# A change to a kernel

A Trainium2 kernel in raw Bass. Each change is traced through the code before it is run; then its result is given, and at the end why.

## The inputs

The reference program's inputs, by name, type and shape:

~~~text
x: float32 [3125, 128]
src: int32 [103125]
dst: int32 [103125]
edge_attr_64: float32 [103125, 64]
L0_gnn_W1: float32 [128, 128]
L0_gnn_b1: float32 [128]
L0_gnn_W2: float32 [128, 128]
L0_gnn_b2: float32 [128]
L1_gnn_W_in: float32 [128, 128]
L1_gnn_b_in: float32 [128]
L1_gnn_W_out: float32 [128, 128]
L1_gnn_b_out: float32 [128]
L1_gnn_w_ih: float32 [384, 256]
L1_gnn_w_hh: float32 [384, 128]
L1_gnn_b_ih: float32 [384]
L1_gnn_b_hh: float32 [384]
L2_gnn_u: float32 [64, 64]
L2_gnn_w1: float32 [256, 256]
L2_gnn_b1: float32 [256]
L2_gnn_w2: float32 [256, 256]
L2_gnn_b2: float32 [256]
L2_gnn_w3: float32 [256, 128]
L2_gnn_b3: float32 [128]
L3_gnn_Ws0: float32 [128, 256]
L3_gnn_Wn0: float32 [128, 256]
L3_gnn_b0: float32 [256]
L3_gnn_Ws1: float32 [256, 128]
L3_gnn_Wn1: float32 [256, 128]
L3_gnn_b1: float32 [128]
~~~

## The kernel

This version passes the check below. Parts that the changes do not touch are left out, as marked.

~~~python
from contextlib import ExitStack
import concourse.bass as bass
from concourse import mybir
F32 = mybir.dt.float32
F32R = mybir.dt.float32r
BF16 = mybir.dt.bfloat16
FP16 = mybir.dt.float16
U8 = mybir.dt.uint8
I32 = mybir.dt.int32
ALU = mybir.AluOpType
ACT = mybir.ActivationFunctionType
AX = mybir.AxisListType
N = 3125
E = 103125
D = 128
DE = 64
LO, HI = 125, 25
# ... lines 18 to 25 left out
QL = 126
NQ = 5
Q_AT = (0, QL, 2 * QL, 3 * QL, NBK + 1 - QL)
# ... lines 29 to 44 left out
NP = CH * NC
# ... lines 46 to 51 left out
INDEX_BANKS = ((0, QL), (QL, NS))
# ... lines 53 to 57 left out
FLAG_FROM = 13
# ... lines 59 to 62 left out
assert LO * HI == N and HI % 2 == 1 and PAIRED + LO == N and EPP * LO == E and GP * GE == EPP and NBK * BW == N and Q_AT[3] + QL >= Q_AT[4] and Q_AT[4] % 2 == 0 and QL % 2 == 0 and NE * EW == N and NGP * EB - 3 == NE
def gnn_program(nc, x, src, dst, edge_attr, p, out):
    with ExitStack() as ctx:
# ... lines 66 to 72 left out
        eaT = sb("eaT", [D, NP], F32)
        rowb = sb("rowb", [D, NP], F32)
        wa = sb("wa", [D, HI * D], F32)
        wb = sb("wb", [D, HI * D], F32)
# ... lines 77 to 87 left out
        mean_w = sb("mean_w", [D, 1], F32)
        cols = sb("cols", [D, 32], F32)
# ... lines 90 to 105 left out
        bank = [ctx.enter_context(nc.psum_tensor(f"bank{i}", [128, 512], F32)) for i in range(8)]
# ... lines 107 to 110 left out
        before = free[:, 0:GP * NS * 2].bitcast(BF16).rearrange("p (g b) -> p g b", g=GP)
# ... lines 112 to 118 left out
        picked = free_all[:QL, at_free + 20000:at_free + 20000 + NQ * QL * 4].bitcast(F32)
        first_edge = free_all[:QL, at_free + 23000:at_free + 23000 + NQ * 4].bitcast(F32)
        lists_i = wa[:QL, 0:NQ * 2 * SLOTS].bitcast(I32)
        list_at = 1800
        half_i = eaT[:QL, list_at - 2 * SLOTS:list_at - SLOTS].bitcast(I32)
        src_odd = eaT[:QL, list_at - SLOTS:list_at]
        hi_i = eaT[:QL, list_at:list_at + SLOTS].bitcast(I32)
        dst_25 = eaT[:QL, list_at + SLOTS:list_at + 2 * SLOTS]
        list_bf = eaT[:QL, list_at + 2 * SLOTS:list_at + 4 * SLOTS].bitcast(BF16).rearrange("p (q k s) -> p q k s", q=2, k=2)
        edge_at = list_at + 4 * SLOTS
        starts_f = eaT[0:1, edge_at:edge_at + NE + 1]
        ends_f = eaT[0:1, edge_at + 128:edge_at + 128 + NE + 1]
# ... lines 131 to 160 left out
        one_bf = wb[:, 6 * TE * DE:6 * TE * DE + 1].bitcast(BF16)[:, 0:1]
        upper = [a[:, :].bitcast(BF16).rearrange("p (w h) -> p w h", h=2) for a in oh_dst_row]
        ea_in = [a[:, r * TE * DE:(r + 1) * TE * DE].rearrange("p (j f) -> p j f", j=TE)
                 for a, n in ((wb, 6), (rowb[:, 2 * nd:], RE - 6)) for r in range(n)]
# ... lines 165 to 170 left out
        l2w1a = wl3[0:DE, 256:512]
        l2w1b = wl3[DE:2 * DE, 256 + D:512]
        l2w1u = wl3[0:DE, 512:768]
        l2w3 = wl3[:, 768:1024].rearrange("p (k n) -> p k n", k=2)
        l2w2 = wl1[:, 3 * D:7 * D].rearrange("p (k n) -> p k n", k=2)
        ws0, wn0 = wl3[:, 0:256], wl3[:, 256:512]
        ws1 = wl3[:, 512:768].rearrange("p (k n) -> p k n", k=2)
        wn1 = wl3[:, 768:1024].rearrange("p (k n) -> p k n", k=2)
        def late(h, a, n):
            return counts_all[:, h, RAW_AT + 4 * a:RAW_AT + 4 * (a + n)].bitcast(F32)
        bias_w = late(22, 0, 2 * D).rearrange("p (k n) -> p k n", k=2)
# ... lines 182 to 188 stand in the diff
        raw_ih = counts_all[:, 19:22, RAW_AT:RAW_AT + 8 * D].bitcast(F32)
        raw_hh = counts_all[:, 19:22, RAW_AT + 8 * D:RAW_AT + 12 * D].bitcast(F32)
        raw = [late(18, 0, D), late(18, D, D)] + [late(19 + w // 2, w % 2 * D, D) for w in range(6)] + [late(19 + g, 2 * D, D) for g in range(3)]
        C_B1, C_B2, C_BIH, C_BHH, C_L2B1, C_L2B2, C_L2B3, C_L3B0, C_L3B1, C_U, C_L2BU = \
            0, 1, 2, 5, 8, 10, 12, 13, 15, 16, 17
        C_BR, C_BZ, C_EPS = 19, 20, 21
        C_BN, C_BF, FOLD_AT = 28, 29, 400
        C_BIN, C_BOUT, C_MIN, C_MOUT, C_MID, C_LOW = 22, 23, 24, 25, 26, 27
        one_hot = stage[:, 0:NP]
        node_no = stage[:, NP:2 * NP]
        g_rows = tmp[:LO, 0, 0:2 * D]
# ... lines 200 to 202 left out
        g_bad = small[:, 6:7]
# ... lines 204 to 206 left out
        g_flag_lists = small[0:1, 4:5].bitcast(I32)
        g_odd = small[:, 5:6]
        g_flag_odd = small[0:1, 7:8].bitcast(I32)
        s = {n: sem(n) for n in (
            "edges_in x_in w_in const_made starts_made idx_made pool_w dve_w "
            "slots_clean list_made list_t list_kept lo_hot key_hot dst_hot unit_made unit_kept ea_made ea_kept deg_in deg_out "
# ... lines 213 to 217 left out
            "flag_lists a_table_made a_key_made a_hot a_used a_kept out_again bias_split ea_twice fold_made fold_kept masks_made l2_b1 l2_b2 bu_made flag_part flag_made "
# ... lines 219 to 302 left out
        def z_group(i, k):
# ... lines 304 to 309 left out
            return wb[:LO, o:o + n * D].rearrange("p (h f) -> p h f", h=n)
# ... lines 311 to 342 left out
        def l2_hidden(st, c, m):
            return tmp[:, 2 * (c % 2) + m, :] if st else wb[:, chunk(2 * (c % 2) + m)]
# ... lines 345 to 358 left out
        def flag_of_lists(eng):
            eng.wait_ge(s["flag_lists"], 2)
            return eng.value_load(g_flag_lists, min_val=0, max_val=1)
# ... lines 362 to 396 left out
        def general_one_hots(dve, k, taken, keep, again=None):
            step = 16 if isinstance(GENERAL[k][0], str) else 32
            with dve.If(taken):
# ... lines 400 to 414 left out
                if again is not None:
                    again()
        def general_products(pe, k, taken, after, again=None):
# ... lines 418 to 431 left out
            with pe.If(taken) if taken is not None else ExitStack():
# ... lines 433 to 440 left out
                if again is not None:
# ... lines 442 to 446 left out
        def _(sp):
# ... lines 448 to 455 left out
            def destinations(e):
                if e == QL // BW + 1:
# ... lines 458 to 479 left out
            sp.wait_ge(s["ea_kept"], -(-sent // (EW * EB)))
            sp.dma_start(deg_row[:, 0:sent], eaT[DE:DE + 1, 0:sent]).then_inc(s["deg_out"], 16)
# ... lines 482 to 486 left out
            with sp.If(flag_of_lists(sp)):
                sp.wait_ge(s["a_kept"], 1)
                sp.dma_start(deg_d.rearrange("(a n) -> a n", a=1), eaT[DE:DE + 1, :]).then_inc(s["deg_again"], 16)
                sp.wait_ge(s["deg_again"], 16)
                degrees_to_tiles(s["deg_again"])
            sp.wait_ge(s["fold_kept"], 3)
            sp.wait_ge(s["bias_split"], 4)
            sp.dma_start(gate_w_d, gate_w).then_inc(s["ws_out"], 16)
            sp.dma_start(eaT[DE:2 * DE, :], eaT[0:DE, :]).then_inc(s["ea_twice"], 16)
# ... lines 496 to 503 left out
            with sp.If(flag_of_odd(sp)):
                sp.wait_ge(s["gates_done"], 4 * NC)
                sp.dma_start(eaT[DE:2 * DE, :], eaT[0:DE, :]).then_inc(s["ea_twice"], 16)
# ... lines 507 to 516 left out
            with sp.If(flag_of(sp)):
                sp.wait_ge(s["g_redo"], R_NODES + 8)
                for k, (g, n) in enumerate(GROUPS):
                    sp.dma_start(rows_of_out(k), wb[:LO, g * D:(g + n) * D]).then_inc(s["out_again"], 16)
                sp.wait_ge(s["out_again"], 16 * NGR)
        @block.gpsimd
        def _(pool):
# ... lines 524 to 532 left out
            nc.gpsimd.memset(mean_w[:, :], 1.0 / D).then_inc(s["const_made"], 1)
            nc.gpsimd.memset(cols[:, C_EPS:C_EPS + 1], EPS).then_inc(s["const_made"], 1)
            nc.gpsimd.memset(g_bad, 0.0)
            nc.gpsimd.memset(ones_bf, 1.0).then_inc(s["const_made"], 1)
            nc.gpsimd.memset(eaT[:, N:NP], 0.0).then_inc(s["pad_made"], 1)
# ... lines 538 to 541 left out
            for a, n in ((0, NQ - 1), (NQ - 1, 1)):
                nc.gpsimd.iota(key_base[:, a:a + n], pattern=[[-QL * BK, n]], base=-Q_AT[a] * BK, channel_multiplier=-BK,
                               allow_small_or_imprecise_dtypes=True)
                nc.gpsimd.iota(past_block[:, a:a + n], pattern=[[QL * BW, n]], base=Q_AT[a] * BW + BW, channel_multiplier=BW,
                               allow_small_or_imprecise_dtypes=True)
                nc.gpsimd.iota(past_two[:, a:a + n], pattern=[[QL * BW, n]], base=Q_AT[a] * BW + 2, channel_multiplier=BW,
# ... lines 548 to 551 left out
            nc.gpsimd.affine_select(out=past_two[:, NQ - 1:NQ], in_=past_two[:, NQ - 1:NQ], compare_op=ALU.is_gt, fill=-1.0, base=last_at - Q_AT[NQ - 1],
# ... lines 553 to 556 left out
            for q in range(NQ):
                pool.wait_ge(s["idx_made"], q + 1)
                for k, ids in enumerate((dst, src)):
                    nc.gpsimd.indirect_dma_start(lists_i[:, (2 * q + k) * SLOTS:(2 * q + k + 1) * SLOTS], None, ids.rearrange("(e a) -> e a", a=1),
                                                 bass.IndirectOffsetOnAxis(list_idx[:QL, q:q + 1], 0)).then_inc(list_in[q], 16)
# ... lines 562 to 564 left out
            for k, c in enumerate((C_BIN, C_BOUT)):
                a = BIAS_AT + PARTS * k
                last = nc.gpsimd.tensor_copy(bias_w[:, k, a:a + PARTS], cols[:, c:c + 1].to_broadcast([D, PARTS]))
# ... lines 568 to 581 left out
        def _(act):
            def col_load(c, ap, n):
                act.dma_start(cols[0:ap.shape[0] // n, c:c + n], ap.rearrange("(k p) -> p k", k=n)).then_inc(s["w_in"], 16)
# ... lines 585 to 597 left out
            act.dma_start(cols[0:DE, C_U:C_U + 1], p["L2_gnn_u"][0:1, :].rearrange("a f -> f a")).then_inc(s["w_in"], 16)
# ... lines 599 to 603 left out
            nc.scalar.activation(small[:, 10:11], mean_w[:, :], ACT.Copy)
            def keep_lists(q):
                a, b = Q_AT[q], Q_AT[q] + QL
                turned = [bank[7][:, :].bitcast(BF16)[:, k * 256:(k + 1) * 256].rearrange("p (j c) -> p j c", j=2) for k in range(2)]
                act.wait_ge(s["list_t"], 2 * q + 2)
                nc.scalar.activation(lo_list[:, a:b, :], turned[0].rearrange("p j c -> p c j")[:, 0:QL, :], ACT.Copy).then_inc(s["list_kept"], 1)
                for m, (j, w) in enumerate(PARTS_KEY):
                    last = nc.scalar.activation(key_list[:, a // 2:b // 2, m, :],
                                                turned[1][:, j, 0:QL].rearrange("p (b j) -> p b j", j=2), ACT.Copy, bias=-float(HI * w))
                if q == NQ - 1:
                    for m in range(2):
                        last = nc.scalar.activation(key_last[:, :, m, :], turned[1][:, 1, last_at - a:QL].rearrange("p (b j) -> p b j", j=2),
                                                    ACT.Copy, bias=-float(HI * m))
                last.then_inc(s["list_kept"], 1)
            def odd_list(e):
                if e == QL // BW + 1:
# ... lines 620 to 628 left out
            def keep_edges(g):
                ne = len(edge_blocks(g))
                act.wait_ge(s["apart_made"], g + 1)
                nc.scalar.activation(eaT[0:DE + 1, EB * g * EW:(EB * g + ne) * EW], bank[5 + g % 2][0:DE + 1, FOLDED_AT:FOLDED_AT + ne * EW], ACT.Copy).then_inc(s["ea_kept"], 1)
# ... lines 633 to 641 left out
            def keep_fold(i):
                if i < 3:
# ... lines 644 to 646 left out
                    if i == 2:
                        nc.scalar.activation(cols[:, C_BF:C_BF + 3], bank[7][:, FOLD_AT:FOLD_AT + 3], ACT.Copy).then_inc(s["fold_kept"], 1)
# ... lines 649 to 651 left out
                if i == 3:
                    nc.scalar.activation(bias_f, bank[7][bias_rows, 0:3 * D], ACT.Copy).then_inc(s["bias_kept"], 1)
                else:
                    g, n = ((0, 4), (4, 2))[i - 4]
                    nc.scalar.activation(wl1[:, (3 + g) * D:(3 + g + n) * D], bank[7][:, 0:n * D], ACT.Copy).then_inc(s["fold_kept"], 1)
# ... lines 657 to 682 left out
            nc.scalar.activation(small[:, 0:1], mean_w[:, :], ACT.Sqrt)
# ... lines 684 to 712 left out
            def deviations(i, part):
                n = n_place(i, part)
                act.wait_ge(s["norm_var"], parts_until(i, part))
                nc.scalar.activation(n["sd"], n["var"], ACT.Sqrt, bias=cols[:LO, C_EPS:C_EPS + 1], scale=1.0 / D).then_inc(s["norm_sd"], 1)
# ... lines 717 to 746 left out
            def hidden_state(c, done):
                nc.scalar.activation(wa[:, chunk(c)], wb[:, chunk(c)], ACT.Relu, bias=cols[:, C_B1:C_B1 + 1]).then_inc(s[done], 1)
# ... lines 749 to 778 left out
            with act.If(taken):
                act.wait_ge(s["g_redo"], R_TILES + 4)
                nc.scalar.activation(n_whole("sd")[:, 0:20], n_whole("var")[:, 0:20], ACT.Sqrt, bias=cols[:LO, C_EPS:C_EPS + 1], scale=1.0 / D).then_inc(s["g_redo"], 1)
# ... lines 782 to 801 left out
            nc.scalar.activation(small[:, 1:2], mean_w[:, :], ACT.Sigmoid)
            for c in range(NC):
# ... lines 804 to 806 left out
                nc.scalar.activation(gate_place(c, 0), bank[0][:, 0:CH], ACT.Sigmoid, bias=cols[:, C_BR:C_BR + 1]).then_inc(s["gate_r"], 1)
                act.wait_ge(s["gates_done"], 4 * c + 2)
                nc.scalar.activation(gate_place(c, 1), bank[1][:, 0:CH], ACT.Sigmoid, bias=cols[:, C_BZ:C_BZ + 1], scale=-1.0).then_inc(s["gate_z"], 1)
# ... lines 810 to 814 left out
                nc.scalar.activation(gate_place(c, 3), gate_place(c, 2), ACT.Tanh, bias=cols[:, C_BN:C_BN + 1]).then_inc(s["gate_n"], 1)
                if c == 5:
                    deviations(1, 0)
            def hidden(st, c):
# ... lines 819 to 822 left out
                for m in range(2):
                    last = nc.scalar.activation(l2_hidden(st, c, m), bank[2 * st + m][:, 0:CH], ACT.Identity, bias=cols[:, bcol + m:bcol + m + 1])
# ... lines 825 to 830 left out
            nc.scalar.activation(small[:, 0:1], mean_w[:, :], ACT.Sqrt)
# ... lines 832 to 860 left out
            for c in range(NC):
                act.wait_ge(s["l3_h"], c + 1)
                for m in range(2):
                    last = nc.scalar.activation((wb, eaT)[m][:, chunk(c)], bank[2 * (c % 2) + m][:, 0:CH], ACT.Relu,
                                                bias=cols[:, C_L3B0 + m:C_L3B0 + m + 1])
# ... lines 866 to 881 left out
            with act.If(taken):
                act.wait_ge(s["g_redo"], R_NODES + 4)
                nc.scalar.activation(n_whole("sd"), n_whole("var"), ACT.Sqrt, bias=cols[:LO, C_EPS:C_EPS + 1], scale=1.0 / D).then_inc(s["g_redo"], 1)
        @block.vector
        def _(dve):
# ... lines 887 to 890 left out
            nc.vector.tensor_scalar(last_dst, g_last, 0.5, 1.0 / BW, ALU.add, ALU.mult).then_inc(s["dve_w"], 1)
            dve.wait_ge(s["dve_w"], landed.next())
            def compare(q0, q1):
                for g in range(GP):
                    nc.vector.tensor_scalar(before[:, g, q0:q1], block_no[:, q0:q1], last_dst[:, g:g + 1], None, ALU.is_gt).then_inc(s["before_made"], 1)
            def list_starts(q):
                b, at_q = (0, 0) if q == 0 else (1, Q_AT[q] - QL)
                nc.vector.scalar_tensor_tensor(picked[:, q * QL:(q + 1) * QL], bank[b][:QL, at_q:at_q + QL], float(GE), ident[:QL, :QL],
                                               ALU.mult, ALU.mult, accum_out=first_edge[:, q:q + 1]).then_inc(s["dve_w"], 1)
                dve.wait_ge(s["dve_w"], landed.next())
                nc.vector.tensor_scalar(list_idx[:QL, q:q + 1], first_edge[:, q:q + 1], float(E - SLOTS), None, ALU.min).then_inc(s["idx_made"], 1)
            def edge_starts(b):
# ... lines 903 to 905 left out
                nc.vector.tensor_scalar(starts_f[:, e0:e1], bank[b][0:1, first:q1 - q0:BW], float(GE), float(E - ECAP), ALU.mult, ALU.min).then_inc(s["dve_w"], 1)
# ... lines 907 to 910 left out
            def make_lists(q):
# ... lines 912 to 914 left out
                nc.vector.tensor_scalar(half_i, l_src, -0.5, 0.5, ALU.add, ALU.mult).then_inc(s["dve_w"], 1)
                nc.vector.tensor_scalar(hi_i, l_src, 0.5 - LO, 0.5 / LO, ALU.add, ALU.mult).then_inc(s["dve_w"], 1)
                nc.vector.tensor_scalar(dst_25, l_dst, float(HI), key_base[:QL, q:q + 1], ALU.mult, ALU.add).then_inc(s["dve_w"], 1)
# ... lines 918 to 921 left out
                nc.vector.scalar_tensor_tensor(dst_25, hi_i, 2.0, dst_25, ALU.mult, ALU.add).then_inc(s["dve_w"], 1)
# ... lines 923 to 927 left out
                nc.vector.scalar_tensor_tensor(src_odd, half_i, -2.0, l_src, ALU.mult, ALU.add).then_inc(s["dve_w"], 1)
                nc.vector.scalar_tensor_tensor(list_bf[:, q % 2, 0, :], hi_i, -float(LO), half_i, ALU.mult, ALU.add).then_inc(s["list_made"], 1)
# ... lines 930 to 938 left out
            nc.vector.tensor_tensor(unsorted, dst_i, dst_next, ALU.is_gt).then_inc(s["dve_w"], 1)
            dve.wait_ge(s["dve_w"], landed.n + 1)
            nc.vector.tensor_reduce(g_bad[:LO, :], unsorted, AX.X, ALU.max).then_inc(s["dve_w"], 1)
# ... lines 942 to 951 left out
            nc.vector.scalar_tensor_tensor(spans[:, 1:NE + 1], ends_f[:, 1:NE + 1], float(GE), starts_f[:, 0:NE], ALU.mult, ALU.subtract).then_inc(s["dve_w"], 1)
# ... lines 953 to 958 left out
            nc.vector.scalar_tensor_tensor(g_bad[0:1, :], g_most[0:1, :], float(ECAP), g_bad[0:1, :], ALU.is_gt, ALU.max).then_inc(s["dve_w"], 1)
            landed.next()
            for g in range(NGP):
                r, n = g % 2, blocks_of(g)
                b0 = g * GB
                dve.wait_ge(s["list_kept"], 2 * min((b0 + n - 1) // QL, NQ - 1) + 2)
# ... lines 965 to 983 left out
                if g == NQ:
                    nc.vector.tensor_tensor(crowded[:QL, :], lists_i.rearrange("p (q s) -> p q s", q=NQ)[:, :, SLOTS - 1], past_block[:QL, :],
                                            ALU.is_lt).then_inc(s["dve_w"], 1)
                    dve.wait_ge(s["dve_w"], landed.next())
                    nc.vector.scalar_tensor_tensor(crowded[:QL, :], list_idx[:QL, :], float(E - SLOTS), crowded[:QL, :], ALU.is_ge, ALU.is_lt).then_inc(s["dve_w"], 1)
                    dve.wait_ge(s["dve_w"], landed.next())
                    nc.vector.tensor_tensor(past_two[:QL, :], lists_i.rearrange("p (q s) -> p q s", q=NQ)[:, :, D], past_two[:QL, :],
                                            ALU.is_lt).then_inc(s["dve_w"], 1)
                    dve.wait_ge(s["dve_w"], landed.next())
                    nc.vector.tensor_tensor(crowded[:QL, :], crowded[:QL, :], past_two[:QL, :], ALU.max).then_inc(s["dve_w"], 1)
                    dve.wait_ge(s["dve_w"], landed.next())
# ... lines 995 to 1003 stand in the diff
                if g >= 2:
                    dve.wait_ge(s["ea_made"], EB * (g - 1))
                r0 = es[0] % RD
                nc.vector.scalar_tensor_tensor(oh_dst[r][:, 0:ne * TE, :],
                                               dst_e[:, r0:r0 + ne, :].rearrange("p e (j a) -> p (e j) a", a=1).to_broadcast([128, ne * TE, EW]), -float(EB * g * EW),
                                               iota_w[:, 0:ne * TE, :],
                                               ALU.add, ALU.is_equal).then_inc(s["dst_hot"], 1)
            bad_lists = flag_of_lists(dve)
            dve.wait_ge(s["ea_made"], NE)
            dve.wait_ge(s["unit_made"], NU)
# ... lines 1014 to 1019 left out
            general_one_hots(dve, 0, bad_lists, lambda c: nc.vector.tensor_copy(eaT[0:DE + 1, chunk(c)], bank[c][0:DE + 1, 0:CH]))
# ... lines 1021 to 1028 left out
            nc.vector.tensor_scalar(g_most[:LO, :], g_most[:LO, :], 120.0, None, ALU.is_gt).then_inc(s["dve_w"], 1)
            landed.next()
            dve.wait_ge(s["dve_w"], landed.next())
            nc.vector.tensor_tensor(g_any[:QL, :], g_most[:QL, :], g_bad[:QL, :], ALU.max).then_inc(s["flag_part"], 1)
            dve.wait_ge(s["sqrt_made"], 1)
            nc.vector.tensor_tensor(dis_col[:, :], dis_col[:, :], dis_tmp[:, :], ALU.mult).then_inc(s["dve_w"], 1)
# ... lines 1035 to 1037 left out
            def scaled_nodes(*groups):
                for g, n in [GROUPS[k] for k in groups]:
                    nc.vector.tensor_tensor(xn[:, g:g + n, :], xn[:, g:g + n, :],
                                            dis_col[:, g:g + n].rearrange("p (h a) -> p h a", a=1).to_broadcast([LO, n, D]),
                                            ALU.mult).then_inc(s["nodes_made"], 1)
            def low_nodes(*groups):
                for i in groups:
                    g, n = GROUPS[i]
                    dve.wait_ge(s["f_hi_made"], i + 1)
                    nc.vector.tensor_tensor(f_lo[:, g:g + n, :], xn[:, g:g + n, :], f_hi[:, g:g + n, :].bitcast(F32),
                                            ALU.subtract).then_inc(s["f_lo_made"], 1)
            scaled_nodes(0)
            dve.wait_ge(s["flag_made"], 1)
            nc.vector.tensor_scalar(g_flag, bank[3][0:1, 0:1], 0.0, None, ALU.is_gt).then_inc(s["flag_made"], 1)
# ... lines 1052 to 1061 left out
            nc.vector.tensor_tensor(dis_rest, dis_col[:, :], dis_part[:, 0, :], ALU.subtract).then_inc(s["dis_split"], 1)
            dve.wait_ge(s["dis_split"], 2)
            nc.vector.tensor_copy(dis_part[:, 1, :], dis_rest).then_inc(s["dis_split"], 1)
            dve.wait_ge(s["dis_split"], 3)
            nc.vector.tensor_tensor(dis_part[:, 2, :], dis_rest, dis_part[:, 1, :], ALU.subtract).then_inc(s["dis_split"], 1)
            dve.wait_ge(s["unit_kept"], NU)
            dve.wait_ge(s["pad_made"], 2)
            conv(0, 0, 0, 0)
            low_nodes(0, 1)
            scaled_nodes(2, 3)
            low_nodes(2)
            conv(0, 0, 0, 2)
            low_nodes(3)
            scaled_nodes(4)
# ... lines 1076 to 1082 stand in the diff
                nc.vector.tensor_reduce(cols[:, C_MID:C_MID + 1], ident[:, BIAS_AT:BIAS_AT + 2 * PARTS].rearrange("p (k n) -> p k n", k=2)[:, :, 1:3], AX.XY, ALU.add)
# ... lines 1084 to 1095 stand in the diff
                    if squared:
                        nc.vector.tensor_tensor(rowb[:, chunk(c)], rowb[:, chunk(c)], rowb[:, chunk(c)], ALU.mult).then_inc(s["rowb_sq"], 1)
                        dve.wait_ge(s["rowb_sq"], c + 1)
                    dve.wait_ge(s["set_d_used"], pair * 6 + (24 * q + 3 * off + 3 + 2))
                    kept = dest(c) if callable(dest) else dest[:, chunk(c)]
                    nc.vector.tensor_tensor(kept, bank[off][:, 0:CH], rowb[:, chunk(c)], ALU.mult).then_inc(s["sum_kept"], 1)
                def body(pair, last):
                    for h in range(2):
                        if first_last or h or not isinstance(pair, int) or pair:
                            conv(q, pair, h, 4)
                        ahead = not (last and h == 1)
                        if ahead:
                            conv(q, pair, h + 1, 0)
                        elif then is not None:
                            conv(then, 0, 0, 0)
                        if early is not None:
# ... lines 1112 to 1115 left out
                        if more is not None:
# ... lines 1117 to 1125 left out
            def lower_halves(i, groups=range(NGR)):
                for k in groups:
                    g, n = GROUPS[k]
                    dve.wait_ge(s["f_hi_made"], i * NGR + k + 1)
                    nc.vector.tensor_tensor(f_lo[:, g:g + n, :], bank[4 + k % 4][:LO, 0:n * D].rearrange("p (h f) -> p h f", h=n),
                                            f_hi[:, g:g + n, :].bitcast(F32), ALU.subtract).then_inc(s["f_lo_made"], 1)
# ... lines 1132 to 1140 left out
            def variances(i, part):
# ... lines 1142 to 1144 left out
                nc.vector.tensor_tensor(n["gap"], even, odd, ALU.subtract)
# ... lines 1146 to 1148 left out
                nc.vector.tensor_tensor(n["gap"], n["gap"], n["gap"], ALU.mult).then_inc(s["dve_w"], 1)
                dve.wait_ge(s["dve_w"], landed.next())
                nc.vector.scalar_tensor_tensor(n["var"], n["gap"], D / 4.0, n["var"], ALU.mult, ALU.add).then_inc(s["norm_var"], 1)
            def scales(i, part):
# ... lines 1153 to 1156 left out
                nc.vector.scalar_tensor_tensor(n["shift"], n["sum"], -0.5, n["scale"], ALU.mult, ALU.mult).then_inc(s["norm_scale"], 1)
            def scaled(i, k):
# ... lines 1159 to 1164 left out
                for h in range(n):
                    last = nc.vector.tensor_scalar(z_group(i, k)[:, h, :], bank[NORM_BANK[i][k]][:LO, h * D:(h + 1) * D],
                                                   p["scale"][:, o + h:o + h + 1], p["shift"][:, o + h:o + h + 1], ALU.mult, ALU.add)
# ... lines 1168 to 1172 left out
            def low_part(i, q, k):
                g, n = GROUPS[k]
                dve.wait_ge(s["f_hi_made"], q * NGR + k + 1)
                nc.vector.tensor_tensor(f_lo[:, g:g + n, :], z_group(i, k), f_hi[:, g:g + n, :].bitcast(F32), ALU.subtract).then_inc(s["f_lo_made"], 1)
            def sum_times_factor(k, dest, again=None):
                general_one_hots(dve, k, taken,
                                 lambda c: nc.vector.tensor_tensor(dest[:, chunk(c)], bank[c][:, 0:CH], rowb[:, chunk(c)], ALU.mult), again)
            def compared(j):
# ... lines 1181 to 1186 left out
                if g is not None:
# ... lines 1188 to 1203 left out
            def all_looked():
# ... lines 1205 to 1213 left out
                nc.vector.tensor_scalar(g_flag_odd, bank[2][0:1, 0:1], 0.0, None, ALU.is_gt).then_inc(s["flag_odd"], 1)
            nc.vector.memset(unlike, 0.0).then_inc(s["dve_w"], 1)
            landed.next()
            nc.vector.tensor_copy(corner, counts[:, HI - 1, PAIRED:N]).then_inc(s["corner_made"], 1)
            dve.wait_ge(s["dve_w"], landed.n)
            def state_times_factor(c, kept, done):
                dve.wait_ge(s[kept], c + 1)
                nc.vector.tensor_tensor(wa[:, chunk(c)], wa[:, chunk(c)], rowb[:, chunk(c)], ALU.mult).then_inc(s[done], 1)
            def states_again():
                nc.vector.tensor_copy(set_buffer(0, 0), counts[:, SETS[0][0]:sum(SETS[0]), chunk(0)])
                for c in range(NC - 1):
                    state_times_factor(c, "fm_again", "fm_again_f")
            def early_states(c):
                look(0, c)
# ... lines 1228 to 1235 stand in the diff
                    state_times_factor(c - 1, "fm_kept", "fm_more")
            flags = []
            neighbour_sum(0, wb, then=1, unrolled=True, early=early_states)
            taken = flags[0]
            dve.wait_ge(s["sum_kept"], NC)
            sum_times_factor(1, wb, states_again)
            lower_halves(1, (0, 1))
            state_times_factor(NC - 1, "fm_kept", "fm_more")
            lower_halves(1, (2, 3))
            conv(1, 0, 0, 2)
            lower_halves(1, (4, 5, 6))
            def with_input(c):
                return nc.vector.scalar_tensor_tensor(wa[:, chunk(c)], wb[:, chunk(c)], cols[:, C_B2:C_B2 + 1], xT[:, chunk(c)], ALU.add, ALU.add)
            def general_with_input(c):
                nc.vector.tensor_tensor(wb[:, chunk(c)], bank[c][:, 0:CH], rowb[:, chunk(c)], ALU.mult).then_inc(s["g_redo"], 1)
# ... lines 1251 to 1267 left out
            def input_added(c):
                nc.vector.scalar_tensor_tensor(wa[:, chunk(c)], tmp[:, 2, :], cols[:, C_B2:C_B2 + 1], xT[:, chunk(c)], ALU.add, ALU.add).then_inc(s["y_made"], 1)
            neighbour_sum(1, lambda c: tmp[:, 2, :], input_added, 2, unrolled=True, early=first_norm)
            general_one_hots(dve, 2, taken, general_with_input)
            with dve.If(taken):
# ... lines 1273 to 1283 left out
                nc.vector.tensor_tensor(gap, even, odd, ALU.subtract)
# ... lines 1285 to 1287 left out
                nc.vector.tensor_tensor(gap, gap, gap, ALU.mult).then_inc(s["g_redo"], 1)
                dve.wait_ge(s["g_redo"], R_TILES + 3)
                nc.vector.scalar_tensor_tensor(var, gap, D / 4.0, var, ALU.mult, ALU.add).then_inc(s["g_redo"], 1)
# ... lines 1291 to 1293 left out
                nc.vector.scalar_tensor_tensor(shift, total, -0.5, scale, ALU.mult, ALU.mult).then_inc(s["g_redo"], 1)
                dve.wait_ge(s["g_redo"], R_TILES + 7)
                for k, (g, n) in enumerate(GROUPS[0:4]):
                    for h in range(n):
                        last = nc.vector.tensor_scalar(z_group(0, k)[:, h, :], bank[NORM_BANK[0][k]][:LO, h * D:(h + 1) * D],
                                                       scale[:, g + h:g + h + 1], shift[:, g + h:g + h + 1], ALU.mult, ALU.add)
# ... lines 1300 to 1321 left out
            dve.wait_ge(s["fold_kept"], 3)
            nc.vector.tensor_tensor(cols[:, C_BR:C_BZ + 1], cols[:, C_BIH:C_BIH + 2], cols[:, C_BHH:C_BHH + 2], ALU.add).then_inc(s["dve_w"], 1)
            nc.vector.tensor_tensor(cols[:, C_BN:C_BN + 1], cols[:, C_BIH + 2:C_BIH + 3], cols[:, C_BF + 2:C_BF + 3], ALU.add)
            dve.wait_ge(s["dve_w"], landed.next())
            nc.vector.tensor_tensor(cols[:, C_BR:C_BZ + 1], cols[:, C_BR:C_BZ + 1], cols[:, C_BF:C_BF + 2], ALU.add).then_inc(s["dve_w"], 1)
            dve.wait_ge(s["dve_w"], landed.next())
            nc.vector.tensor_scalar(cols[:, C_BZ:C_BZ + 1], cols[:, C_BZ:C_BZ + 1], -1.0, None, ALU.mult).then_inc(s["dve_w"], 1)
# ... lines 1329 to 1332 left out
            general_one_hots(dve, 4, odd_kind, lambda c: nc.vector.tensor_copy(wb[:, chunk(c)], bank[c][:, 0:CH]))
            with dve.If(odd_kind):
                dve.wait_ge(s["ea_twice"], 16)
                nc.vector.tensor_scalar(edge_rows, rowb[bias_rows, :], cols[bias_rows, C_MIN:C_MIN + 1], None, ALU.mult).then_inc(s["odd_w"], 1)
                dve.wait_ge(s["odd_w"], 1)
                nc.vector.scalar_tensor_tensor(edge_rows, wb[bias_rows, 0:NP], cols[bias_rows, C_MOUT:C_MOUT + 1], edge_rows, ALU.mult, ALU.add).then_inc(s["odd_w"], 1)
                dve.wait_ge(s["odd_w"], 2)
                nc.vector.tensor_scalar(wb[:, 0:NP], wb[:, 0:NP], 1.0, None, ALU.max).then_inc(s["odd_w"], 1)
                dve.wait_ge(s["odd_w"], 3)
                nc.vector.reciprocal(wb[:, 0:NP], wb[:, 0:NP]).then_inc(s["odd_w"], 1)
                dve.wait_ge(s["odd_w"], 4)
                nc.vector.tensor_scalar(has_edges, edge_rows, 0.0, None, ALU.is_gt)
                nc.vector.tensor_copy(cols[:, C_BN:C_BN + 1], cols[:, C_BIH + 2:C_BIH + 3])
                nc.vector.tensor_tensor(cols[:, C_BR:C_BZ + 1], cols[:, C_BIH:C_BIH + 2], cols[:, C_BHH:C_BHH + 2], ALU.add).then_inc(s["odd_w"], 1)
                dve.wait_ge(s["odd_w"], 5)
                nc.vector.tensor_scalar(cols[:, C_BZ:C_BZ + 1], cols[:, C_BZ:C_BZ + 1], -1.0, None, ALU.mult).then_inc(s["odd_w"], 1)
                dve.wait_ge(s["odd_w"], 6)
            general_one_hots(dve, 5, odd_kind,
                             lambda c: nc.vector.tensor_tensor(wb[:, chunk(c)], bank[c][:, 0:CH], wb[:, chunk(c)], ALU.mult))
            for c in range(NC):
                dve.wait_ge(s["gates_done"], 4 * c + 3)
                dve.wait_ge(s["gate_r"], c + 1)
                nc.vector.scalar_tensor_tensor(gate_place(c, 2), bank[3][:, 0:CH], cols[:, C_BHH + 2:C_BHH + 3], gate_place(c, 0), ALU.add, ALU.mult).then_inc(s["gate_h"], 1)
# ... lines 1356 to 1362 left out
                if c == 5:
                    variances(1, 0)
                    dve.wait_ge(s["l2_bias"], 1)
                    nc.vector.tensor_tensor(cols[:, C_L2BU:C_L2BU + 2], cols[:, C_L2B1:C_L2B1 + 2], bank[7][:, 0:2], ALU.add).then_inc(s["bu_made"], 1)
# ... lines 1367 to 1372 left out
                nc.vector.tensor_tensor(gate_place(c, 0), gate_place(c, 3), xT[:, chunk(c)], ALU.subtract).then_inc(s["dve_w"], 1)
                dve.wait_ge(s["dve_w"], landed.next())
                nc.vector.tensor_tensor(gate_place(c, 0), gate_place(c, 0), gate_place(c, 1), ALU.mult).then_inc(s["dve_w"], 1)
                dve.wait_ge(s["dve_w"], landed.next())
                nc.vector.scalar_tensor_tensor(wa[:, chunk(c)], xT[:, chunk(c)], 2.0, gate_place(c, 0), ALU.mult, ALU.add).then_inc(s["gate_y"], 1)
            def leaky(st, c):
                dve.wait_ge(s[f"l2_b{st + 1}"], c + 1)
                for m in range(2):
                    h = l2_hidden(st, c, m)
                    last = nc.vector.scalar_tensor_tensor(h, h, 0.01, h, ALU.mult, ALU.max)
# ... lines 1383 to 1391 left out
            for c in range(NC):
# ... lines 1393 to 1419 left out
                nc.vector.scalar_tensor_tensor(wa[:, chunk(c)], bank[4][:, 0:CH], cols[:, C_L2B3:C_L2B3 + 1], xT[:, chunk(c)],
# ... lines 1421 to 1441 left out
            def general_with_state(c):
                nc.vector.tensor_tensor(wa[:, chunk(c)], bank[c][:, 0:CH], rowb[:, chunk(c)], ALU.mult).then_inc(s["g_redo"], 1)
                dve.wait_ge(s["g_redo"], R_TILES + 9 + c)
                return nc.vector.tensor_tensor(wa[:, chunk(c)], wa[:, chunk(c)], xT[:, chunk(c)], ALU.add)
            def own_part(c):
                dve.wait_ge(s["l3_y"], c + 1)
                nc.vector.scalar_tensor_tensor(wa[:, chunk(c)], bank[2 + c % 2][:, 0:CH], cols[:, C_L3B1:C_L3B1 + 1], xT[:, chunk(c)],
# ... lines 1449 to 1469 left out
            with dve.If(taken):
                for c in range(NC):
                    dve.wait_ge(s["g_redo"], R_SUMS + NC)
                    nc.vector.scalar_tensor_tensor(wa[:, chunk(c)], bank[c][:, 0:CH], cols[:, C_L3B1:C_L3B1 + 1], wa[:, chunk(c)], ALU.add, ALU.add).then_inc(s["g_redo"], 1)
# ... lines 1474 to 1481 left out
                nc.vector.tensor_tensor(n_whole("gap"), even, odd, ALU.subtract)
# ... lines 1483 to 1485 left out
                nc.vector.tensor_tensor(n_whole("gap"), n_whole("gap"), n_whole("gap"), ALU.mult).then_inc(s["g_redo"], 1)
                dve.wait_ge(s["g_redo"], R_NODES + 3)
                nc.vector.scalar_tensor_tensor(n_whole("var"), n_whole("gap"), D / 4.0, n_whole("var"), ALU.mult, ALU.add).then_inc(s["g_redo"], 1)
# ... lines 1489 to 1491 left out
                nc.vector.scalar_tensor_tensor(n_whole("shift"), n_whole("sum"), -0.5, n_whole("scale"), ALU.mult, ALU.mult).then_inc(s["g_redo"], 1)
                dve.wait_ge(s["g_redo"], R_NODES + 7)
                for k, (g, n) in enumerate(GROUPS):
                    for h in range(n):
                        last = nc.vector.tensor_scalar(wb[:LO, (g + h) * D:(g + h + 1) * D], bank[k][:LO, h * D:(h + 1) * D],
                                                       n_whole("scale")[:, g + h:g + h + 1], n_whole("shift")[:, g + h:g + h + 1], ALU.mult, ALU.add)
                last.then_inc(s["g_redo"], 1)
        @block.tensor
        def _(pe):
            mm = nc.tensor.matmul
# ... lines 1502 to 1504 left out
            for b, (q0, q1) in enumerate(INDEX_BANKS):
                for g in range(GP):
                    pe.wait_ge(s["before_made"], GP * b + g + 1)
                    last = mm(bank[b][:, 0:q1 - q0], ones_bf[:LO, :].to_broadcast([LO, D]), before[:, g, q0:q1], start=g == 0, stop=g == GP - 1)
                last.then_inc(s["before_summed"], 1)
            def transpose_lists(q):
# ... lines 1511 to 1513 left out
                for k in range(2):
                    pe.wait_ge(s["list_made"], 2 * q + k + 1)
                    for j in range(2):
                        last = nc.tensor.transpose(flat[:, (2 * k + j) * 128:(2 * k + j) * 128 + QL], list_bf[:, q % 2, k, j * 128:(j + 1) * 128],
                                                   ident_bf[:QL, :QL])
                    last.then_inc(s["list_t"], 1)
            def fold_quads(g):
                pe.wait_ge(s["apart_kept"], g + 1)
                for k in range(len(edge_blocks(g))):
                    last = mm(bank[5 + g % 2][0:DE + 1, FOLDED_AT + k * EW:FOLDED_AT + (k + 1) * EW], apart[:, g % 2, k, :], fold[:, 0:EW], start=True, stop=True)
                last.then_inc(s["apart_made"], 1)
            xn = wa[:LO, :].rearrange("p (h f) -> p h f", h=HI)
            def x_turned(i):
# ... lines 1527 to 1533 stand in the diff
                    last = nc.tensor.transpose(bank[7][:, h * LO:(h + 1) * LO], xn[:, g + h, :], ident[:LO, :LO])
                last.then_inc(s["xt_made"], 1)
            def x_times_w(i):
                g, n = GROUPS[i]
                if i == 0:
                    pe.wait_ge(s["w_in"], 14 * 16)
                pe.wait_ge(s["xt_kept"], i + 1)
                for h in range(n):
                    last = mm(bank[7][:LO, h * D:(h + 1) * D], xT[:, tile_nodes(g + h)], wt["L0_gnn_W1"], start=True, stop=True)
                last.then_inc(s["xw_made"], 1)
            def fold_step(i):
# ... lines 1545 to 1547 left out
                elif i < 4:
                    pe.wait_ge(s["raw_kept"], i)
                    if i == 3:
                        pe.wait_ge(s["fold_kept"], 1)
                        pe.wait_ge(s["bias_w_made"], 1)
                else:
                    pe.wait_ge(s["bias_kept"], 1)
                    pe.wait_ge(s["fold_kept"], i - 3)
                if i < 3:
                    for k in range(4 if i < 2 else 1):
                        last = nc.tensor.transpose(bank[7][:, k * D:(k + 1) * D], raw[2 + 4 * i + k], ident[:, :])
                    if i == 2:
                        for g in range(3):
                            for k in range(2):
                                last = mm(bank[7][:, FOLD_AT + g:FOLD_AT + g + 1], wt[f"wih{2 * g + k}"], cols[:, C_BIN + k:C_BIN + k + 1], start=(k == 0), stop=(k == 1))
                    last.then_inc(s["raw_t"], 1)
                    return
                if i == 3:
                    for g in range(3):
                        for k in range(2):
                            last = mm(bank[7][:, g * D:(g + 1) * D], bias_w[:, k, :], wt[f"wih{2 * g + k}"], start=(k == 0), stop=(k == 1))
                else:
                    for k in range(4 if i == 4 else 2):
                        w = 4 * (i - 4) + k
                        last = mm(bank[7][:, k * D:(k + 1) * D], raw[w % 2], wt[f"wih{w}"], start=True, stop=True)
                last.then_inc(s["fold_made"], 1)
            transpose_lists(0)
            for g in range(NGP):
# ... lines 1576 to 1578 left out
                for u, (ug, i, n) in enumerate(UNITS):
# ... lines 1580 to 1583 left out
                    for b in range(n):
                        keys = oh_key[r][:, (i + b) // 2, :, :, (i + b) % 2].rearrange("p m k -> p (m k)")
                        mm(bank[u % UB][:, b * BK:(b + 1) * BK], oh_lo[r][:, i + b, :, 0], keys[:, 0:BK], start=True, stop=False)
                        if g == NGP - 1:
                            mm(bank[u % UB][:, b * BK:b * BK + 2 * HI], oh_lo[r][:, i + b, :, 1],
                               oh_last[:, (i + b) // 2, :, :, (i + b) % 2].rearrange("p m k -> p (m k)"), start=False, stop=False)
                        last = mm(bank[u % UB][:, b * BK + 2 * HI:(b + 1) * BK], oh_lo[r][:, i + b, :, 1], keys[:, BK:NK * HI], start=False, stop=True)
# ... lines 1591 to 1594 left out
                if g >= 2:
                    pe.wait_ge(s["ea_kept"], g - 1)
                pe.wait_ge(ea_ready[r], 16 * edges_of_side(g))
                for k, e in enumerate(edge_blocks(g)):
                    for j in range(TE):
                        quad = 32 * (j % 4)
                        at = (k * TE + j) * EW
                        mm(bank[5 + r][quad:quad + 32, k * (DE + 1):k * (DE + 1) + DE], oh_dst_row[r][:, at:at + 32], ea_in[e % RE][:, j, :], start=(j < 4), stop=(j >= 4))
                    for j in range(TE):
                        quad = 32 * (j % 4)
                        at = (k * TE + j) * EW
                        last = mm(bank[5 + r][quad:quad + 32, k * (DE + 1) + DE:(k + 1) * (DE + 1)], upper[r][:, at:at + 32, 1], one_bf, start=(j < 4), stop=(j >= 4))
                    last.then_inc(s["ea_made"], 1)
                if g:
                    fold_quads(g - 1)
                if 0 <= g - FOLD_FROM < FOLD_STEPS:
# ... lines 1611 to 1619 stand in the diff
            fold_quads(NGP - 1)
            pe.wait_ge(s["ea_kept"], NGP)
            for h in range(2 * SENT, HI):
                last = mm(bank[7][:LO, h:h + 1], eaT[DE:DE + 1, tile_nodes(h)], ident[DE:DE + 1, DE:DE + 1], start=True, stop=True)
            last.then_inc(s["deg_turned"], 1)
            pe.wait_ge(s["unit_kept"], NU)
            pe.nop().then_inc(s["g_used"], 1)
            pe.nop().then_inc(s["o_used"], 1)
            pe.nop().then_inc(s["a_used"], 1)
            general_products(pe, 0, bad_lists, [("xt_kept", NGR)])
            pe.wait_ge(s["flag_part"], 2)
            mm(bank[3][0:1, 0:1], g_any[:QL, :], mean_w[:QL, 0:1], start=True, stop=True).then_inc(s["flag_made"], 1)
            taken = flag_of(pe)
            def sum_chunk(q, t, h, between=None, looking=False, middle=None):
                for u, (first, n) in enumerate(SETS):
# ... lines 1635 to 1650 left out
                    if u == 2 and middle is not None:
                        middle(t * 2 + h)
                    if u == 3 and between is not None:
                        between(t * 2 + h)
                    rhs = set_buffer(u, m)
                    for k in range(n):
                        mm(bank[h][:, 0:CH], f_hi[:, first + k, :], rhs[:, k, :], start=(first + k == 0), stop=False)
                        last = mm(bank[h][:, 0:CH], f_lo[:, first + k, :], rhs[:, k, :], start=False, stop=(first + k == HI - 1))
                    last.then_inc(s["set_a_used"] if u % 2 else s["set_d_used"], 1)
            def turned(j):
# ... lines 1661 to 1663 left out
                if look_bank(j) is bank[7] and look_bank(j - 1) is bank[7]:
                    pe.wait_ge(s["unlike_made"], j)
                for i in range(n):
                    of = words[:, HI - 1, (h + i) * LO:(h + i + 1) * LO] if g is None else words[:, 2 * (g + i) + r, h * LO:(h + 1) * LO]
# ... lines 1668 to 1687 left out
            def spread(bnk, parts, n):
                for h in range(n):
                    for k in range(3):
                        last = mm(bnk[:, h * LO:(h + 1) * LO], parts[:, k, h:h + 1].to_broadcast([LO, D]), ident_bf[:LO, :LO], start=(k == 0), stop=(k == 2))
# ... lines 1692 to 1722 left out
            def state_tiles(k):
                g, n = GROUPS[k]
                for h in range(n):
                    last = mm(bank[4 + k % 4][:LO, h * D:(h + 1) * D], wa[:, tile_nodes(g + h)], wt["L0_gnn_W2"], start=True, stop=True)
# ... lines 1727 to 1747 left out
            general_products(pe, 1, taken, [("sum_kept", NC), ("fm_more", NC - 1)], tiles_again)
# ... lines 1749 to 1774 left out
            for c in range(NC):
                if c == NC - 1:
                    pe.wait_ge(s["odd_made"], 1)
                    mm(bank[2][0:1, 0:1], g_odd[:LO, :], mean_w[:LO, 0:1], start=True, stop=True).then_inc(s["flag_odd"], 1)
# ... lines 1779 to 1781 left out
            def input_gates(c, g, two_sums):
                last = mm(bank[g][:, 0:CH], wt[f"wih{2 * g}"], wa[:, chunk(c)], start=True, stop=not two_sums and g == 2)
                if two_sums:
                    mm(bank[g][:, 0:CH], wt[f"wih{2 * g + 1}"], wb[:, chunk(c)], start=False, stop=False)
                if g < 2:
                    last = mm(bank[g][:, 0:CH], wt[f"whh{g}"], xT[:, chunk(c)], start=False, stop=not two_sums)
                if two_sums:
                    last = mm(bank[g][:, 0:CH], bias_bf[:, g * D:(g + 1) * D], has_edges[:, chunk(c)], start=False, stop=True)
                last.then_inc(s["gates_done"], 1)
            def gates(two_sums):
                for c in range(NC):
# ... lines 1793 to 1802 left out
                    mm(bank[3][:, 0:CH], wt["whh2"], xT[:, chunk(c)], start=True, stop=True).then_inc(s["gates_done"], 1)
# ... lines 1804 to 1808 left out
                    if c == 4:
                        pe.wait_ge(s["l2w_in"], 80)
                        for m in range(2):
                            last = mm(bank[7][:, m:m + 1], l2w1u[:, m * D:(m + 1) * D], cols[0:DE, C_U:C_U + 1], start=True, stop=True)
# ... lines 1813 to 1832 left out
            def hidden1(c):
# ... lines 1834 to 1836 left out
                for m in range(2):
                    mm(bank[m][:, 0:CH], l2w1x[:, m * D:(m + 1) * D], xT[:, chunk(c)], start=True, stop=False)
                if c == 0:
                    pe.wait_ge(s["ea_twice"], 16)
                mm(bank[0][:, 0:CH], l2w1a[:, 0:D], eaT[0:DE, chunk(c)], start=False, stop=True)
                mm(bank[1][:, 0:CH], l2w1b, eaT[DE:2 * DE, chunk(c)], start=False, stop=True).then_inc(s["l2_h1"], 1)
            def hidden2(c):
# ... lines 1844 to 1848 left out
                for m in range(2):
                    for k in range(2):
                        last = mm(bank[2 + m][:, 0:CH], l2w2[:, k, m * D:(m + 1) * D], l2_hidden(0, c, k), start=(k == 0), stop=(k == 1))
                last.then_inc(s["l2_h2"], 1)
            def result(c):
# ... lines 1854 to 1856 left out
                for k in range(2):
                    last = mm(bank[4][:, 0:CH], l2w3[:, k, :], l2_hidden(1, c, k), start=(k == 0), stop=(k == 1))
# ... lines 1859 to 1896 left out
            for c in range(NC):
# ... lines 1898 to 1901 left out
                for m in range(2):
                    mm(bank[2 * (c % 2) + m][:, 0:CH], ws0[:, m * D:(m + 1) * D], xT[:, chunk(c)], start=True, stop=False)
                    last = mm(bank[2 * (c % 2) + m][:, 0:CH], wn0[:, m * D:(m + 1) * D], wa[:, chunk(c)], start=False, stop=True)
                last.then_inc(s["l3_h"], 1)
            def hidden_tile(o, n):
                mm(o, wb[:, n], wn1[:, 0, :], start=True, stop=False)
                return mm(o, eaT[:, n], wn1[:, 1, :], start=False, stop=True)
            node_tiles(4, hidden_tile, "l3_hk")
            def own_state(b, c):
                mm(bank[b][:, 0:CH], ws1[:, 0, :], wb[:, chunk(c)], start=True, stop=False)
                return mm(bank[b][:, 0:CH], ws1[:, 1, :], eaT[:, chunk(c)], start=False, stop=True)
# ... lines 1913 to 1954 left out
~~~

## The check

Each version is built for the chip and then run in the instruction-level simulator with its race detector on. The run must end, and the outputs must be finite and agree with the reference within bounds. A version can fail by a data race, a semaphore race, a deadlock, NaN or inf, wrong values, a read of memory that it has not written, or a refusal by the build. The simulator fills memory that was never written with NaN and refuses most reads of bytes that still belong to an earlier tile.

## Change 1, to the kernel above

~~~diff
--- before.py
+++ after.py
@@ -182,7 +182,7 @@
         BIAS_AT, PARTS = 96, 3
         bias_rows = slice(BIAS_AT, BIAS_AT + 2 * PARTS)
         bias_f = eaT[bias_rows, 0:3 * D]
-        bias_part = wb[bias_rows, 14 * D:17 * D].bitcast(BF16)[:, 0:3 * D]
+        bias_part = eaT[bias_rows, 3 * D:6 * D].bitcast(BF16)[:, 0:3 * D]
         bias_bf = wl1[bias_rows, 0:3 * D].bitcast(BF16)[:, 0:3 * D]
         has_edges = eaT[bias_rows, :].bitcast(BF16)[:, 0:NP]
         edge_rows = eaT[bias_rows, :].bitcast(BF16)[:, NP:2 * NP]
@@ -995,9 +995,9 @@
                     nc.vector.tensor_reduce(g_most[:QL, :], crowded[:QL, :], AX.X, ALU.max).then_inc(s["dve_w"], 1)
                     dve.wait_ge(s["dve_w"], landed.next())
                     nc.vector.tensor_tensor(g_bad[:QL, :], g_bad[:QL, :], g_most[:QL, :], ALU.max).then_inc(s["flag_part"], 1)
-                if g == FLAG_FROM + 1:
+                if g == FLAG_FROM + 3:
                     dve.wait_ge(s["flag_lists"], 1)
-                    nc.vector.tensor_scalar(g_flag_lists, bank[5][0:1, 400:401], 0.0, None, ALU.is_gt).then_inc(s["flag_lists"], 1)
+                    nc.vector.tensor_scalar(g_flag_lists, bank[7][0:1, 0:1], 0.0, None, ALU.is_gt).then_inc(s["flag_lists"], 1)
                 es = edge_blocks(g)
                 ne = len(es)
                 dve.wait_ge(dst_ready[g % 3], 16 * sum(len(edge_blocks(i)) for i in range(g % 3, g + 1, 3)))
@@ -1076,7 +1076,7 @@
             low_nodes(4)
             scaled_nodes(5, 6)
             low_nodes(5, 6)
-            def bias_parts():
+            def bias_masks():
                 dve.wait_ge(s["const_made"], 7)
                 for m, a in ((C_MIN, BIAS_AT), (C_MOUT, BIAS_AT + PARTS)):
                     nc.vector.tensor_reduce(cols[:, m:m + 1], ident[:, a:a + PARTS], AX.X, ALU.add)
@@ -1084,12 +1084,13 @@
                 nc.vector.tensor_reduce(cols[:, C_LOW:C_LOW + 1], ident[:, BIAS_AT + 2:BIAS_AT + 2 * PARTS:PARTS], AX.X, ALU.add).then_inc(s["masks_made"], 1)
                 dve.wait_ge(s["bias_kept"], 1)
                 dve.wait_ge(s["masks_made"], 1)
-                mid, low = cols[bias_rows, C_MID:C_MID + 1], cols[bias_rows, C_LOW:C_LOW + 1]
-                for m in (mid, low):
-                    nc.vector.tensor_copy(bias_part, bias_f).then_inc(s["bias_split"], 1)
-                    dve.wait_ge(s["bias_split"], 1 if m is mid else 3)
-                    nc.vector.scalar_tensor_tensor(bias_f if m is mid else bias_bf, bias_part, m, bias_f, ALU.mult, ALU.subtract).then_inc(s["bias_split"], 1)
-                    dve.wait_ge(s["bias_split"], 2 if m is mid else 4)
+            def bias_part_taken(k):
+                m = cols[bias_rows, (C_MID, C_LOW)[k]:(C_MID, C_LOW)[k] + 1]
+                dve.wait_ge(s["bias_split"], 2 * k)
+                nc.vector.tensor_copy(bias_part, bias_f).then_inc(s["bias_split"], 1)
+                dve.wait_ge(s["bias_split"], 2 * k + 1)
+                nc.vector.scalar_tensor_tensor((bias_f, bias_bf)[k], bias_part, m, bias_f, ALU.mult, ALU.subtract).then_inc(s["bias_split"], 1)
+                dve.wait_ge(s["bias_split"], 2 * k + 2)
             def neighbour_sum(q, dest, more=None, then=None, unrolled=False, first_last=True, squared=False, early=None):
                 def keep(pair, off):
                     c = pair * 2 + off
@@ -1228,8 +1229,10 @@
                 if c == 0:
                     dve.wait_ge(s["row_kept"], NGR)
                     dve.wait_ge(s["pads_made"], 2)
-                if c == 1:
-                    bias_parts()
+                if c == 4:
+                    bias_masks()
+                if c in (5, 6):
+                    bias_part_taken(c - 5)
                 if c == 3:
                     flags.append(flag_of(dve))
                 if c:
@@ -1527,7 +1530,7 @@
                 g, n = GROUPS[i]
                 if i == 0:
                     pe.wait_ge(s["x_in"], 16 * (PAIRS + 1))
-                    pe.wait_ge(s["fold_kept"], 3)
+                    pe.wait_ge(s["flag_lists"], 2)
                 else:
                     pe.wait_ge(s["xw_kept"], i)
                 for h in range(n):
@@ -1611,9 +1614,9 @@
                     fold_step(g - FOLD_FROM)
                 if g == FLAG_FROM:
                     pe.wait_ge(s["flag_part"], 1)
-                    pe.wait_ge(s["ea_kept"], g)
-                    mm(bank[5][0:1, 400:401], g_bad[:QL, :], mean_w[:QL, 0:1], start=True, stop=True).then_inc(s["flag_lists"], 1)
-                if g == FLAG_FROM + 2:
+                    pe.wait_ge(s["fold_kept"], 3)
+                    mm(bank[7][0:1, 0:1], g_bad[:QL, :], mean_w[:QL, 0:1], start=True, stop=True).then_inc(s["flag_lists"], 1)
+                if g == FLAG_FROM + 5:
                     bad_lists = flag_of_lists(pe)
                 if 0 <= g - X_STEPS < 2 * NGR:
                     (x_turned, x_times_w)[(g - X_STEPS) % 2]((g - X_STEPS) // 2)
~~~

### Trace

1. The hunks in order.
- H1: `bias_part` moves from `wb[96:102, 1792:2176]` to `eaT[96:102, 384:768]`; its bf16 view of 384 elements covers fp32 columns 384 to 575.
- H2: the VectorE read of the flag moves from g = 14 to g = 16, and from `bank[5][0:1, 400:401]` to `bank[7][0:1, 0:1]`; semaphore `flag_lists`.
- H3: `bias_parts` is renamed `bias_masks`.
- H4: the split loop becomes `bias_part_taken(k)`; semaphore `bias_split`.
- H5: the masks move from c = 1 to c = 4, the two split halves to c = 5 and 6.
- H6: `x_turned(0)` waits on `flag_lists >= 2` in place of `fold_kept >= 3`.
- H7: the flag matmul at g = 13 targets `bank[7]` and waits on `fold_kept >= 3` in place of `ea_kept >= 13`; TensorE's `flag_of_lists` moves from g = 15 to g = 18.

2. H1, overlaps. `bias_f` is columns 0 to 383 of rows 96 to 101, so it is disjoint from `bias_part`. The lists start at `list_at - 2 * SLOTS`. `list_bf` holds 4·SLOTS bf16 as (2, 2, s) and is sliced to j·128 for j < 2, so SLOTS is 256 or more; 256 gives column 1288, past 575. `keep_edges` writes rows 0 to 64 only, and `starts_f` is row 0. Both SBUF inputs of the `scalar_tensor_tensor` start at partition 96. First write is `tensor_copy(bias_part, bias_f)`, then a `bias_split` wait, then the read.

3. H1, later users. `sp.dma_start(eaT[DE:2 * DE, :], eaT[0:DE, :])` overwrites rows 64 to 127, now including `bias_part`. It follows `sp.wait_ge(s["bias_split"], 4)`, the increment of the last reader. `has_edges` and `edge_rows` are written after `dve.wait_ge(s["ea_twice"], 16)`. Both are ordered.

4. H3 to H5, counts. k = 0: wait 0, copy gives 1, wait 1, subtract gives 2, wait 2. k = 1: wait 2, copy 3, wait 3, subtract 4, wait 4. This is the old sequence. Does `early_states` reach c = 6? NP = CH·NC is at least 3125, and eight banks are indexed `bank[c]`; `GROUPS` has seven groups, of four tiles where `x_turned` fills 4·125 columns. With CH at most 512, NC is 7 or 8. `body` handles two chunks per pair, and `if c:` must reach `state_times_factor(NC - 2)` at c = NC − 1, since with `fm_kept` only NC − 1 is called outside. So c runs to at least 6. The call site of `early` is left out. SP's wait on 4 comes later, and the printed consumers of `ea_twice` lie after this sum; no cycle shows.

5. H7, placement of the matmul. Within g, `fold_step(g - FOLD_FROM)` precedes the flag matmul. `keep_fold` handles i = 0 to 5. In the old code `x_turned(0)` waited on `fold_kept >= 3`. For the new wait, fold step 5 must be issued at g ≤ 13, so FOLD_FROM ≤ 8. FOLD_FROM is left out. If it is larger, TensorE waits on its own later matmul.

6. Which keep gives `fold_kept` = 3? Printed increments: i = 2 gives 1 (`cols[:, C_BF:C_BF + 3]`), i = 4 gives 2, i = 5 gives 3. `fold_step` waits `fold_kept >= 1` at i = 3, `i - 3` = 1 at i = 4, 2 at i = 5, which agrees. So 3 marks ScalarE's last fold read of `bank[7][:, 0:256]`, and the flag matmul onto column 0 follows it.

7. Other users of `bank[7]`: `transpose_lists` and `keep_lists`, q = 0 to 4. The fold steps share the bank and come after them in the passing code. VectorE at g = NQ = 5 already reads all five lists. `odd_list` is mostly left out. The degree matmuls into `bank[7][:LO, h:h + 1]` follow the loop, after the x steps.

8. The window between the flag write (g = 13) and its read (VectorE g = 16). The next writer is `x_turned(0)`, at g = X_STEPS, now behind `flag_lists >= 2`, the increment on the VectorE read. That orders the write after the read. Does it imply the removed `fold_kept >= 3`? Read follows `flag_lists >= 1`, from the matmul, which follows `fold_kept >= 3`. It does.

9. Cycle test for H6. VectorE's read at g = 16 comes after its trips up to 15. Trip 15 has `dve.wait_ge(s["ea_made"], EB * 14)`, which needs TensorE's edge groups 0 to 13, done before the flag matmul of g = 13. The early part of trip 16 (left out) makes one-hots in buffer r = g % 2, so it must wait for TensorE's unit use of group 14. TensorE reaches `x_turned(0)` at the end of trip X_STEPS. If X_STEPS ≥ 14, group 14's units precede it and VectorE gets through. If X_STEPS ≤ 13 the outcome differs: at 13, TensorE blocks before group 14, and below 13 it blocks before its own flag matmul. X_STEPS is left out. The 14 x steps need X_STEPS + 13 < NGP. NBK + 1 − QL ≤ 4·126 and NBK·BW = 3125 give NBK = 625 as the fitting value; NGP cannot be formed from it.

10. TensorE's `flag_of_lists` at g = 18. It needs VectorE's read at g = 16, which depends on TensorE's groups up to 14 only. TensorE's trips 16 to 18 need VectorE's one-hots of those trips, which need `ea_made` of EB·(g − 1), earlier groups. No cycle. `bad_lists` is defined only if NGP ≥ 19; with fold steps followed by 14 x steps, NGP is at least about 20.

11. Bank conflict on the read. VectorE reads `bank[7]` quadrant 0 at g = 16. The Trainium skill, PSUM — Partial Sum Buffer, states that two engines on one bank and quadrant collide even for reads. ScalarE's fold reads end before the matmul, and its x keeps follow `xt_made`, which follows the read. Bank 5 loses two accesses. The removed `ea_kept >= 13` guarded only that bank-5 write; trip 14 still waits `ea_kept >= 13` itself.

12. Accumulation bits. The matmul has `start=True, stop=True`, and no group is open in `bank[7]` at g = 13; x steps each start anew. `g_bad[:QL]` is unchanged behind `flag_part >= 1`. `flag_lists` still gets two increments in order, 1 then 2.

13. Weighing. No fault follows from the printed lines. The open risk is a deadlock, depending on FOLD_FROM and X_STEPS, both unseen. The riskiest new access is VectorE's read of `bank[7][0:1, 0:1]` against the x transposes, closed by `pe.wait_ge(s["flag_lists"], 2)`. The forecast is a pass, with a deadlock as the main alternative.

Verdict before the run: it passes the check (chance of passing: 66 in 100).

### Result

The version passed the check.

## Why change 1 passed

A near version failed with a data race:

~~~text
RaceCondition: Single-core race (core 0)
WRITE(wb) without proper synchronization with prior op READ(wb) which is Activation instruction #402, but this WRITE is only synchronized with Activation instructions through #401.
Prior Instruction I-2858 : ACT Activation wait:S[sum_kept]>=5 out=[dt.float32@wa_set+1568:[[3200, 128], [1, 392]]] in=[dt.float32@wb_set+1568:[[3200, 128], [1, 392]], dt.float32@cols_set:[[32, 128], [1, 1]], 1, 0] func=ActivationFunctionType.Relu  update:S[fm_kept]++1
Current Instruction I-3975 : DVE TensorCopy wait:S[bias_split]>=0 out=[dt.bfloat16@wb_set+617984:[[6400, 6], [1, 384]]] in=[dt.float32@eaT_set+301056:[[3136, 6], [1, 384]]]  update:S[bias_split]++1
~~~

From that version to this one:

~~~diff
--- before.py
+++ after.py
@@ -183,5 +183,5 @@
         bias_rows = slice(BIAS_AT, BIAS_AT + 2 * PARTS)
         bias_f = eaT[bias_rows, 0:3 * D]
-        bias_part = wb[bias_rows, 14 * D:17 * D].bitcast(BF16)[:, 0:3 * D]
+        bias_part = eaT[bias_rows, 3 * D:6 * D].bitcast(BF16)[:, 0:3 * D]
         bias_bf = wl1[bias_rows, 0:3 * D].bitcast(BF16)[:, 0:3 * D]
         has_edges = eaT[bias_rows, :].bitcast(BF16)[:, 0:NP]
~~~

The rule is in the message: a write needs a semaphore chain back to another engine's earlier read of those bytes. The Trainium skill, Trainium Architecture — The Big Picture, agrees that engines synchronize only through semaphores.

The change moves the bias split from c = 1 to c = 5 and 6. In the near version `bias_part` stays in `wb`: offset 617984 = 96·6400 + 3584 is row 96, fp32 columns 1792 to 1983. I-2858, the Relu of `hidden_state`, reads `wb` columns 1568 to 1959, chunk 4 of width 392. I-3975 is `tensor_copy(bias_part, bias_f)` with k = 0, at c = 5. It precedes `state_times_factor(c - 1, "fm_kept", "fm_more")`, so VectorE has waited for `fm_kept` 4, while chunk 4's read likely gives 5. Those columns hold the neighbour sum, so a late read on a chip would take bias bits (not run).

In the first kernel the split ended at c = 1 on `bias_split` 4, before `keep` wrote chunk 4, and the read waits `sum_kept>=5`.

`bias_part = eaT[bias_rows, 3 * D:6 * D]` removes the overlap: columns 384 to 575 lie beside `bias_f` (0 to 383), and the DMA onto `eaT[DE:2 * DE, :]` follows `sp.wait_ge(s["bias_split"], 4)`. The simulator pass settles nothing about the chip.

The trace in hindsight. The forecast was right. Steps 2 and 3 decided it by clearing the new place of `bias_part`. The trace never linked that move to the later split, and step 13 ranked the `bank[7]` read as riskiest, whereas the near version broke on `wb`. Step 2 (SLOTS), 4 (call of `early`), 5 (FOLD_FROM), 7 (order of folds and lists), 9 and 10 (X_STEPS, NGP, the wait in trip 16) and 11 (ScalarE's x keeps) rested on left-out lines. The message settles NC = 3136/392 = 8. The finished run settles the deadlock doubt in the simulator, so FOLD_FROM is at most 8.

To carry over. When a step that uses scratch carved from a shared buffer moves to a later loop trip, convert the scratch to column numbers and check which chunk is live there at the new trip, and which semaphore value the writer has waited for by then.
